# A change to a kernel

A Trainium2 kernel in raw Bass. Each change is traced through the code before it is run; then its result is given, and at the end why.

## The inputs

From the reference program:

~~~python
kernel_name = 'mk_seq_postln_d1_jaxref_r8_310f0e'
~~~

The reference program's inputs, by name, type and shape:

~~~text
L0_attn_x: float32 [16, 512, 128]
L0_attn_Wq: float32 [128, 128]
L0_attn_Wk: float32 [128, 128]
L0_attn_Wv: float32 [128, 128]
L0_attn_Wo: float32 [128, 128]
L0_attn_G1: float32 [128, 8]
L0_attn_G2: float32 [8, 128]
L0_attn_gamma: float32 [128]
L0_attn_beta: float32 [128]
L0_attn_theta: float32 [16, 1, 8]
L0_ffn_router_w: float32 [8, 128]
L0_ffn_rg: float32 [8, 128, 512]
L0_ffn_ru: float32 [8, 128, 512]
L0_ffn_rd: float32 [8, 512, 128]
L0_ffn_sg: float32 [128, 1024]
L0_ffn_su: float32 [128, 1024]
L0_ffn_sd: float32 [1024, 128]
~~~

## The kernel

This version passes the check below. Parts that the changes do not touch are left out, as marked.

~~~python
import concourse.bass as bass
from concourse import mybir
from contextlib import ExitStack
f32 = mybir.dt.float32
f32r = mybir.dt.float32r
bf16 = mybir.dt.bfloat16
i32 = mybir.dt.int32
u32 = mybir.dt.uint32
ALU = mybir.AluOpType
ACT = mybir.ActivationFunctionType
AX = mybir.AxisListType
P = 128
# ... lines 13 to 20 stand in the diff
SLOTS = E * CAP
RW = D + 3
NT = B * S
NOWHERE = 4.0 * NT
CT = CAP // P
LATE = 5
NB = 6
FIRST_LATE = B - 1 - LATE
EARLY = B - LATE
GROUPS = [(0, 4), (4, 4), (8, 2)]
# ... lines 31 to 36 left out
def build(nc, x, wqk, wvg, g1t, g2, wo, gamma, beta, theta, rwt, rg, ru, rd, sg, su, sd, out):
    x_v = x.rearrange("b (c p) d -> b p c d", p=P)
    out_v = out.rearrange("b (c p) d -> b p c d", p=P)
    ctx = ExitStack()
    with ctx:
        def sb(name, shape, dt=f32):
            return ctx.enter_context(nc.sbuf_tensor(name, shape, dt))
        def sem(name):
            return ctx.enter_context(nc.semaphore(name))
        xg_d = nc.dram_tensor("dispatched_rows", [SLOTS, RW], f32, kind="Internal").ap()
        sum_d = nc.dram_tensor("summed_rows", [NT, D], f32, kind="Internal").ap()
# ... lines 48 to 54 stand in the diff
        bits = sb("bits", [P, 8])
        cosine = sb("cosine", [P, 1])
        iota8 = sb("iota8", [P, 2 * NC, 8])
        eoff = sb("eoff", [P, NC, 8])
        minus_half = sb("minus_half", [P, 8])
        gam = sb("gam", [P, D])
        bet = sb("bet", [P, D])
        empty = sb("empty", [P, CT * RW])
        zeros = sb("zeros", [P, D])
        theta_s = sb("theta_s", [P, 2])
        phase = sb("phase", [P, 2])
        table = sb("table", [P, 2, S])
# ... lines 67 to 69 left out
        xgT_lo = sb("xgT_lo", [P, 2, CAP], f32r)
        we_hi = sb("we_hi", [P, 2, 2, FR], f32r)
        we_lo = sb("we_lo", [P, 2, 2, FR], f32r)
        wqk_hi, wqk_lo = we_hi[:, 1, 0], we_lo[:, 1, 0]
        wvg_hi, wvg_lo = we_hi[:, 1, 1, 0:2 * D], we_lo[:, 1, 1, 0:2 * D]
        warm = sb("warm", [P, 1])
        xin = sb("xin", [P, 2, NC, D])
        xb = sb("xb", [P, 2, NC, D])
        xhi = xgT_hi[:, 1, 0:2 * S].rearrange("p (i n) -> p i n", i=2)
        xlo = xgT_lo[:, 1, 0:2 * S].rearrange("p (i n) -> p i n", i=2)
# ... lines 80 to 89 stand in the diff
        y2 = sb("y2", [P, NC, D])
        pos_n = y2[:].rearrange("p c d -> p (c d)")
        wv = sb("wv", [P, NC, D])
        s1 = sb("s1", [P, NC, D])
        before_f, g1t_s, g2_s = wv[:, 0], s1[0:8, 0], s1[0:8, 1]
        x1 = sb("x1", [P, 2, NC, RW])
        x1T = sb("x1T", [P, S])
        st = sb("st", [P, NC, 6])
        mv = sb("mv", [P, NC, 2])
        mv2 = sb("mv2", [P, NC, 2])
# ... lines 100 to 121 left out
        sf = sb("sf", [P, 2, S])
        xs = empty[:, 0:2 * S].rearrange("p (i c d) -> p i c d", i=2, c=NC)
        def flat(t):
            axes = "abcdef"[:len(t.shape) - 1]
            return t[:].rearrange(f"p {' '.join(axes)} -> p ({' '.join(axes)})")
        xg = flat(QM)[:, 0:2 * CT * RW].rearrange("p (e j d) -> p e j d", e=2, j=CT)
        ye = flat(VP)[:, 0:2 * CT * D].rearrange("p (e j d) -> p e j d", e=2, j=CT)
        wraw = flat(QT).rearrange("p (e g n) -> p e g n", e=2, g=2)
        wd = flat(KT)[:, 0:2 * FR].rearrange("p (e f d) -> p e f d", e=2, f=FR // P)
        he = sb("he", [P, 2, FR // P, S])
# ... lines 132 to 138 stand in the diff
        goal_i = sb("goal_i", [P, 2, CT], i32)
        mv3 = sb("mv3", [P, NB, NC, 2])
        minus_mean = sb("minus_mean", [P, NB, NC])
        rs3 = sb("rs3", [P, NB, NC])
        shift = sb("shift", [P, NB, NC])
        EB2 = ctx.enter_context(nc.psum_tensor("energy_banks", [P, 2, 512], f32))
        banks = [ctx.enter_context(nc.psum_tensor(f"bank{i}", [P, 512], f32)) for i in range(6)]
        PB, OB, SBK, GB, UB = banks[0:2], banks[2], banks[3], banks[4], banks[5]
        EB = [EB2[:, 0], EB2[:, 1], GB, UB]
        ld_w = sem("weights_loaded"); ld_q = sem("wqk_loaded"); ld_g = sem("wv_g1_g2_loaded"); ld_t = sem("theta_loaded"); z_vp = sem("values_cleared"); z_qm = sem("q_by_head_cleared"); ld_x = sem("x_loaded"); c_pool = sem("pool_constants"); c_id = sem("identity")
        c_dve = sem("dve_constants"); c_sin = sem("table_ready"); c_g = sem("g1g2_product"); c_warm = sem("act_table_warm")
        pe_xT = sem("x_transposed")
        pe_qk = sem("qk_projected")
        pe_vg = sem("vg_projected")
# ... lines 153 to 159 stand in the diff
        pe_lg = sem("logits")
        pe_gt = sem("shared_gate")
        pe_up = sem("shared_up")
        pe_dn = sem("shared_down")
        a_x1h = sem("x1hi_ready"); v_x1l = sem("x1lo_ready"); a_sf = sem("shared_silu"); v_h = sem("shared_hidden"); v_xs = sem("shared_added")
        pe_pos = sem("positions")
        a_xhi = sem("xhi_ready"); a_silu = sem("silu_ready"); a_v = sem("v_ready"); a_th = sem("gate_ready")
        a_kt = sem("kt_ready"); a_out = sem("out_copied"); a_x1T = sem("x1T_ready"); a_tw = sem("route_tanh")
        v_xlo = sem("xlo_ready"); v_qk = sem("qk_turned"); v_mask = sem("energies_masked"); v_S = sem("state_masked")
        v_y = sem("gated"); v_bn = sem("stats"); v_ag = sem("moments"); v_ve = sem("variance_eps"); v_ln = sem("ln_steps")
        v_x1 = sem("x1_ready"); v_lg = sem("logits_copied"); v_rt = sem("route_steps"); v_M = sem("choices_ready")
        v_gap = sem("gap_ready"); v_slot = sem("slots_ready"); v_pos = sem("positions_read")
        v_e0 = sem("first_expert_noted"); v_tok = sem("tokens_noted")
        v_M2 = sem("mean_square_steps"); v_P = sem("slot_steps")
        g_xb = sem("x_beta"); g_r1 = sem("rstd1"); g_r2 = sem("rstd2")
        g_sc = sem("rows_dispatched")
        g_qm = (sem("q_by_head_first"), sem("q_by_head_second"))
        sp_x1 = sem("sums_stored"); xs_free = sem("sums_kept")
        e_ld = sem("expert_weights_loaded"); e_ldx = sem("expert_rows_loaded"); e_xT = sem("e_transposed"); e_gt = sem("e_gate"); e_gu = sem("e_up"); e_dn = sem("e_down")
        e_hi = sem("e_xhi"); e_lo = sem("e_xlo"); e_silu = sem("e_silu"); e_h = sem("e_hidden"); e_y = sem("e_copied")
        e_w = sem("e_weights_split"); s_ld = sem("shared_loaded"); s_w = sem("shared_split")
        e_ix = sem("e_goal_steps"); e_goal = sem("e_goals")
        e_sc = (sem("e_scattered_even"), sem("e_scattered_odd"))
        m_ld = [sem(f"m_loaded{i}") for i in range(NB)]; m_st = [sem(f"m_stored{i}") for i in range(NB)]
        m_x1 = sem("m_x1_loaded"); m_x1T = sem("m_x1_transposed"); m_a = sem("m_x1T_ready")
        m_s = sem("m_shift"); sp_x1b = sem("x1_stored")
        m_bn = sem("m_stats"); m_ag = sem("m_moments"); m_ve = sem("m_variance_eps"); m_r = sem("m_rstd"); m_o = sem("m_normed")
        def need(eng, s, value):
            if value > 0:
                eng.wait_ge(s, value)
# ... lines 190 to 203 left out
        def position_bank(b):
            if no_ffn(b):
                return GB[:, 0:8 * NC]
            return SBK[:, P:P + 8 * NC]
# ... lines 208 to 224 left out
        def _(sp):
# ... lines 226 to 228 left out
            for dst, src in [(g1t_s, g1t), (g2_s, g2), (sq[:, 1, 0:D], wvg)]:
                sp.dma_start(dst, src).then_inc(ld_g, 16)
            for dst, src in [(bet[:], beta.rearrange("(o d) -> o d", o=1).broadcast_to([P, D])), (wo_s[:], wo), (rwt_s[:], rwt),
                             (gam[:], gamma.rearrange("(o d) -> o d", o=1).broadcast_to([P, D]))]:
# ... lines 233 to 238 left out
            sp.wait_ge(c_pool, 1)
# ... lines 240 to 247 left out
            def step(b, par):
# ... lines 249 to 256 left out
                    for dst in (sum_b[b - 2], x1_d[n - 1]):
                        sp.dma_start(dst.rearrange("p (c d) -> p c d", c=NC), x1[:, par, :, 0:D]).then_inc(sp_x1b, 16)
                    need(sp, sp_x1b, 32 * n)
                def keep_sum(q):
                    need(sp, v_xs, q + 1)
                    sp.dma_start(sum_b[b - 3], xs[:, 1 - par].rearrange("p c d -> p (c d)")).then_inc(sp_x1, 16)
                    need(sp, sp_x1, 16 * (q + 1))
                    sp.sem_inc(xs_free, 1)
                if shared_turn(b - 1) is not None:
# ... lines 266 to 278 stand in the diff
                    load_weights(0, 0)
                if b == B + 1:
                    sp.wait_ge(g_sc, P * (B + 1))
                    load_rows(0, 0)
                if b == B + 1:
                    keep_sum(EARLY - 1)
            stage1(sp, step)
            sp.wait_ge(e_ldx, 16)
            load_rows(1, 1)
# ... lines 288 to 299 left out
            def load_x1(n):
                need(sp, m_x1T, n - 1)
                sp.dma_start(x1t.rearrange("p c d -> p (c d)"), x1_d[n - 1]).then_inc(m_x1, 16)
# ... lines 303 to 326 left out
        def _(gp):
            g = nc.gpsimd
            g.memset(ident[:], 0.0).then_inc(c_id, 1)
            gp.wait_ge(c_id, 1)
            g.affine_select(out=ident[:], in_=ident[:], compare_op=ALU.not_equal, fill=1.0, base=0,
                            pattern=[[-1, P]], channel_multiplier=1).then_inc(c_id, 1)
            g.memset(zeros[:], 0.0).then_inc(c_pool, 1)
            g.iota(pos_n, [[1, S]], base=0, channel_multiplier=0,
                   allow_small_or_imprecise_dtypes=True).then_inc(c_pool, 1)
            g.memset(bits[:], 1.0).then_inc(c_pool, 1)
            gp.wait_ge(c_pool, 3)
            g.affine_select(out=bits[:], in_=bits[:], compare_op=ALU.is_ge, fill=0.0, base=0,
                            pattern=[[-16, 8]], channel_multiplier=1).then_inc(c_pool, 1)
            gp.wait_ge(c_pool, 4)
            g.affine_select(out=bits[:], in_=bits[:], compare_op=ALU.is_ge, fill=0.0, base=7,
                            pattern=[[16, 8]], channel_multiplier=-1).then_inc(c_pool, 1)
            g.memset(causal[:], 1.0).then_inc(c_pool, 1)
            g.memset(before_f, 1.0).then_inc(c_pool, 1)
            g.memset(ones[:], 1.0).then_inc(c_pool, 1)
            g.memset(headmask[:], 1.0).then_inc(c_pool, 1)
            g.memset(minus_half[:], -0.5).then_inc(c_pool, 1)
            g.memset(seen[:], 0.0).then_inc(c_pool, 1)
            g.iota(iota8[:], [[0, 2 * NC], [1, 8]], base=0, channel_multiplier=0,
# ... lines 350 to 366 stand in the diff
                   allow_small_or_imprecise_dtypes=True).then_inc(c_pool, 1)
            g.iota(x1[:, 1, :, D], [[1, NC]], base=-S, channel_multiplier=NC,
                   allow_small_or_imprecise_dtypes=True).then_inc(c_pool, 1)
            g.memset(expert[:], 0.0).then_inc(c_pool, 1)
# ... lines 371 to 377 stand in the diff
            def step(b, par):
                f = b + 1
                if within(b, 1, B):
                    need(gp, v_ve, 2 * b - 1)
                    g.tensor_tensor(rs[:], ve[:], minus_half[:, 0:NC], ALU.pow).then_inc(g_r1, 1)
                if within(b, 1, B):
                    need(gp, v_ve, 2 * b)
                    g.tensor_tensor(rr[:, 1 - par], vq[:], minus_half[:].rearrange("p (a c) -> p a c", a=2),
                                    ALU.pow).then_inc(g_r2, 1)
                if within(b, -1, 14):
                    need(gp, ld_x, 16 * (f + 1))
                    need(gp, v_ln, 8 * (f - 1))
                    g.tensor_tensor(xb[:, 1 - par], xin[:, 1 - par], bet[:].unsqueeze(1).broadcast_to([P, NC, D]),
                                    ALU.add).then_inc(g_xb, 1)
                if b == 1:
                    gp.wait_ge(s_ld, 48)
                    for i in (0, 1):
                        g.tensor_copy(ws_hi[:, i], sraw[i]).then_inc(s_w, 1)
# ... lines 396 to 402 stand in the diff
                if within(b, 2, B + 1):
                    need(gp, g_sc, P * (b - 1))
                    need(gp, v_slot, b - 1)
                    need(gp, v_e0, b - 1)
                    need(gp, v_tok, b - 1)
                    need(gp, a_tw, b - 1)
                    for j in range(2 * NC):
                        g.indirect_dma_start(out=xg_d, out_offset=bass.IndirectOffsetOnAxis(ap=slot[:, par, j:j + 1], axis=0),
                                             in_=x1[:, par, j % NC, :], in_offset=None, bounds_check=SLOTS - 1,
                                             oob_is_err=False).then_inc(g_sc, 16)
            stage1(gp, step)
            gp.wait_ge(pe_vg, 2 * B)
            def split(k, kp):
                for i in (0, 1):
                    need(gp, e_ld, 48 * (k + 1))
                    g.tensor_copy(we_hi[:, kp, i], wraw[:, kp, i]).then_inc(e_w, 1)
                    need(gp, e_w, 4 * k + 2 * i + 1)
# ... lines 420 to 422 left out
            gp.wait_ge(sp_x1, 16 * EARLY)
            gp.wait_ge(sp_x1b, 32 * LATE)
            def step(e, par):
                if within(e, 0, E - 2):
                    split(e + 1, 1 - par)
                need(gp, e_goal, e + 1)
                need(gp, e_sc[1 - par], 8 * CT * (e + par))
                for n, (t0, cnt) in enumerate(GROUPS):
                    need(gp, e_y, 3 * e + n + 1)
# ... lines 432 to 435 left out
            stage2(gp, step)
            def group(g):
                for n in range(FIRST_JOB[g], FIRST_JOB[g] + len(JOBS[g])):
                    i = n % NB
                    need(gp, m_ve, 2 * (n + 1))
                    need(gp, m_o, 4 * (n - NB + 1))
                    nc.gpsimd.tensor_tensor(rs3[:, i], ve[:], minus_half[:, 0:NC], ALU.pow).then_inc(m_r, 1)
                    need(gp, m_r, n + 1)
                    nc.gpsimd.tensor_tensor(shift[:, i], minus_mean[:, i], rs3[:, i], ALU.mult).then_inc(m_s, 1)
            stage3(gp, group)
        @block.scalar
        def _(act):
            a = nc.scalar
            act.wait_ge(c_pool, 1)
            a.activation(warm[:], zeros[:, 0:1], ACT.Silu).then_inc(c_warm, 1)
            def clear(t, count):
                return a.activation(t.rearrange("p (a n) -> p a n", n=P), zeros[:].unsqueeze(1).broadcast_to([P, count // P, P]), ACT.Copy)
            clear(VP[:, 0].rearrange("p c n -> p (c n)"), 4 * 512).then_inc(z_vp, 1)
            def silu(f, par, i):
                need(act, pe_qk, 4 * f + i + 1)
                need(act, v_qk, 4 * f + i - 1)
# ... lines 457 to 459 left out
            def copy_out(b, c, par):
                need(act, pe_av, 4 * b + c + 1)
                need(act, pe_wo, b - 1)
                a.activation(oT[:, par, P * c:P * (c + 1)], OB[:, P * c:P * (c + 1)], ACT.Copy).then_inc(a_out, 1)
            def values(f, par, i):
                need(act, pe_vg, 2 * f + i + 1)
                need(act, pe_av, 4 * (f - 1))
# ... lines 467 to 479 left out
            def step(b, par):
                f, fp = b + 1, 1 - par
                front, core = within(b, -1, 14), within(b, 0, B - 1)
# ... lines 483 to 486 left out
                if b == -1:
                    clear(flat(QM)[:, 0:32 * P], 32 * P).then_inc(z_qm, 1)
# ... lines 489 to 496 left out
                    a.activation(xhi[:, 1], x1T[:], ACT.Copy).then_inc(a_x1h, 1)
                if within(b, 1, B) and not out_first:
                    copy_out(b - 1, 3, 1 - par)
                if front:
                    silu(f, fp, 0)
                shared_silu(b, 0)
                if core:
                    copy_out(b, 0, par)
                shared_silu(b, 1)
# ... lines 506 to 517 stand in the diff
                shared_silu(b, 3)
                if front:
                    silu(f, fp, 2)
                    silu(f, fp, 3)
                shared_silu(b, 4)
                if front:
                    values(f, fp, 0)
                    values(f, fp, 1)
                shared_silu(b, 5)
                if front:
                    for i in (0, 1):
                        need(act, pe_kt, 2 * f + i + 1)
                        need(act, pe_S, NS * (f - 1))
                        a.activation(Kt[:, fp, 2 * i:2 * i + 2], PB[i][:].rearrange("p (c n) -> p c n", c=2),
                                     ACT.Copy).then_inc(a_kt, 1)
                if core:
# ... lines 534 to 545 left out
            def vp_view(par, c):
                v = VP[:, par, c]
# ... lines 548 to 585 left out
            def group(g):
# ... lines 587 to 593 left out
                def shared_silu(f):
                    need(act, pe_gt, 8 * r + f + 1)
                    need(act, v_h, 8 * r + f - 1)
                    a.activation(sf[:, f % 2], (GB[:], EB2[:, 0])[f % 2], ACT.Silu).then_inc(a_sf, 1)
# ... lines 598 to 609 left out
                elif g < LATE - 1:
# ... lines 611 to 614 left out
        def _(dve):
# ... lines 616 to 618 left out
            turns = KT[:, 0]
            def link(ins):
                n_c[0] += 1
                ins.then_inc(c_dve, 1)
                dve.wait_ge(c_dve, n_c[0])
            dve.wait_ge(c_pool, 5)
            link(v.tensor_reduce(cosine[:], bits[:], AX.X, ALU.add))
            link(v.tensor_scalar(phase[:, 0:1], cosine[:], 0.25, None, ALU.mult))
            link(v.tensor_scalar(phase[:, 1:2], cosine[:], 1.5707963267948966, None, ALU.mult))
# ... lines 628 to 635 left out
            link(v.tensor_copy(wvg_hi, sq[:, 1, 0:2 * D]))
            link(v.tensor_tensor(wvg_lo, sq[:, 1, 0:2 * D], wvg_hi.bitcast(f32), ALU.subtract))
            dve.wait_ge(ld_t, 16)
            link(v.tensor_scalar(table[:, 0], pos_n, theta_s[:, 0:1], None, ALU.mult))
            link(v.tensor_scalar(table[:, 1], pos_n, theta_s[:, 1:2], None, ALU.mult))
            link(v.tensor_scalar(turns, table[:], 0.15915494309189535, phase[:, 0:1], ALU.mult, ALU.add))
            link(v.tensor_scalar(turns, turns, MAGIC, None, ALU.add))
            link(v.tensor_scalar(turns, turns, MAGIC, None, ALU.subtract))
            for part in TWO_PI:
# ... lines 645 to 651 stand in the diff
                need(dve, a_silu, 4 * f + i + 1)
                if i == 0 and f == 0:
                    dve.wait_ge(c_sin, 1)
                need(dve, pe_av, 4 * (f - 1))
                if i < 2:
                    need(dve, g_qm[1], P * (f - 1))
                activated, angles = sq[:, i % 2], table[:, i % 2]
                if i < 2:
                    activated, angles = (z.rearrange("p (g n) -> p g n", g=2) for z in (activated, angles))
# ... lines 661 to 675 stand in the diff
                    need(dve, pe_dn, q + 1)
                    need(dve, xs_free, q + 1)
                    v.tensor_tensor(xs[:, 1 - par], x1[:, 1 - par, :, 0:D],
                                    UB[:].rearrange("p (c d) -> p c d", c=NC), ALU.add).then_inc(v_xs, 1)
            def shared_hidden(b, f, q=None):
                q = shared_turn(b) if q is None else q
                if q is not None:
                    n = 8 * q + f
                    need(dve, a_sf, n + 1)
                    need(dve, pe_up, n + 1)
                    if f == 0:
                        need(dve, pe_dn, q)
                    v.tensor_tensor(hs[:, f], sf[:, f % 2], UB[:], ALU.mult).then_inc(v_h, 1)
# ... lines 689 to 695 left out
            def scale_x1(b, buf):
# ... lines 697 to 699 left out
                for c in range(NC):
                    v.tensor_scalar(x1[:, buf, c, 0:D], s1[:, c], mv2[:, c, 0:1], rr[:, buf, 0, c:c + 1],
                                    ALU.subtract, ALU.mult).then_inc(v_x1, 1)
                v.tensor_scalar(x1[:, buf, :, D], x1[:, buf, :, D], 2.0 * S, None, ALU.add).then_inc(v_tok, 1)
            def step(b, par):
                f, fp = b + 1, 1 - par
                front = within(b, -1, 14)
                back, route = within(b, 1, B), within(b, 2, B + 1)
# ... lines 708 to 727 left out
                if back:
                    need(dve, pe_wo, b)
                    need(dve, a_th, 2 * b)
                    v.scalar_tensor_tensor(y2[:].rearrange("p c d -> p (c d)"), th[:, 1 - par], 1.0, PB[0][:], ALU.add,
                                           ALU.mult).then_inc(v_y, 1)
# ... lines 733 to 747 left out
                if route:
# ... lines 749 to 756 left out
                    v.tensor_tensor(gapr[:], gap[:], rr[:, par, 1], ALU.mult).then_inc(v_gap, 1)
                    v.tensor_copy(ixf[:].rearrange("p k c -> p c k"), ix8[:, :, 0:2]).then_inc(v_M, 1)
                    need(dve, v_M, 6 * (b - 2) + 1)
                    v.tensor_tensor(oh[:], iota8[:], ixf[:].rearrange("p k c -> p (k c)").unsqueeze(2).broadcast_to([P, 2 * NC, 8]),
# ... lines 761 to 763 left out
                if back:
                    for c in range(NC):
                        v.scalar_tensor_tensor(wv[:, c], y2[:, c], mv[:, c, 0:1], gam[:], ALU.subtract,
                                               ALU.mult).then_inc(v_ln, 1)
# ... lines 768 to 770 left out
                    for c in range(NC):
                        v.scalar_tensor_tensor(s1[:, c], wv[:, c], rs[:, c:c + 1], xb[:, 1 - par, c], ALU.mult,
# ... lines 773 to 780 left out
                if back:
# ... lines 782 to 789 left out
                    v.tensor_tensor(vq[:, 1], vq[:, 1], mv2[:, :, 1], ALU.mult).then_inc(v_M2, 1)
                    need(dve, v_M2, 3 * (b - 1) + 3)
                    v.tensor_scalar(vq[:, 1], vq[:, 1], EPS_RMS, None, ALU.add).then_inc(v_ve, 1)
                if route:
                    need(dve, pe_pos, b - 1)
                    posb = position_bank(b).rearrange("p (c e) -> p c e", c=NC)
                    v.tensor_scalar(over[:], posb, float(CAP), FAR, ALU.is_ge, ALU.mult).then_inc(v_P, 1)
# ... lines 797 to 800 left out
                if route:
# ... lines 802 to 808 left out
                    for k in (0, 1):
                        v.tensor_tensor(pick[:, NC * k:NC * (k + 1)], oh[:, NC * k:NC * (k + 1)], slotv[:],
                                        ALU.mult).then_inc(v_M, 1)
# ... lines 812 to 817 left out
                if back and not no_ffn(b):
# ... lines 819 to 826 left out
            def step(e, par):
                def goals(k, kp):
                    need(dve, e_ldx, 16 * (k + 1))
                    v.tensor_scalar(second[:], xg[:, kp, :, D + 1], expert[:, 0:1], 2.0, ALU.is_equal,
                                    ALU.mult).then_inc(e_ix, 1)
                    need(dve, e_ix, 4 * k + 1)
                    v.scalar_tensor_tensor(second[:], second[:], 1.0, xg[:, kp, :, D + 2], ALU.subtract,
                                           ALU.mult).then_inc(e_ix, 1)
                    v.tensor_scalar(expert[:], expert[:], 1.0, None, ALU.add).then_inc(e_ix, 1)
                    need(dve, e_ix, 4 * k + 3)
                    v.tensor_scalar(share[:, kp], second[:], 0.5, 0.5, ALU.mult, ALU.add).then_inc(e_ix, 1)
# ... lines 838 to 841 left out
                def split(k, kp, groups):
                    for i in groups:
# ... lines 844 to 847 left out
                        cols = slice(P * t0, P * (t0 + n))
                        v.tensor_tensor(xgT_lo[:, kp, cols], PB[(3 * kp + i) % 2][:, 0:P * n],
                                        xgT_hi[:, kp, cols].bitcast(f32), ALU.subtract).then_inc(e_lo, 1)
                def group(n):
                    hp = (n + par) % 2
                    for f in range(4):
# ... lines 854 to 859 left out
                        v.tensor_tensor(he[:, hp, f, 0:w], sq[:, f % 2, 0:w], EB[2 + f % 2][:, 0:w],
                                        ALU.mult).then_inc(e_h, 1)
                def rows(n):
# ... lines 863 to 866 left out
                    v.tensor_tensor(ye[:, par, t0:t0 + cnt], (OB, SBK)[(n + par) % 2][:, 0:P * cnt].rearrange("p (t d) -> p t d", t=cnt),
                                    share[:, par, t0:t0 + cnt].unsqueeze(2).broadcast_to([P, cnt, D]), ALU.mult).then_inc(e_y, 1)
# ... lines 869 to 876 left out
                rows(0)
                group(2)
                rows(1)
                rows(2)
            stage2(dve, step)
            def group(g):
# ... lines 883 to 888 left out
                def spread(n):
# ... lines 890 to 896 left out
                    v.tensor_scalar(minus_mean[:, i], mv3[:, i, :, 0], -1.0, None, ALU.mult).then_inc(m_ve, 1)
                    v.tensor_scalar(ve[:], mv3[:, i, :, 1], EPS, None, ALU.add).then_inc(m_ve, 1)
                def hidden(f):
# ... lines 900 to 904 left out
                    v.tensor_tensor(hs[:, f], sf[:, f % 2], (UB[:], EB2[:, 1])[f % 2], ALU.mult).then_inc(v_h, 1)
# ... lines 906 to 932 left out
        def _(pe):
# ... lines 934 to 939 left out
            def project(f, i):
# ... lines 941 to 944 left out
                elif i == 1:
# ... lines 946 to 948 left out
                elif i == 2:
                    need(pe, a_silu, 4 * f + 1)
                    need(pe, v_y, f - 1)
                else:
                    need(pe, a_silu, 4 * f + 2)
                    need(pe, v_lg, f - 2)
                cols = slice(P * i, P * (i + 1))
                three(PB[bank][:], wqk_hi[:, cols], wqk_lo[:, cols], xhi[:, 0], xlo[:, 0]).then_inc(pe_qk, 1)
            def step(b, par):
# ... lines 958 to 1016 stand in the diff
                        return
                    n = 8 * q + f
                    ff = slice(P * f, P * (f + 1))
                    if f == 0:
                        need(pe, a_x1h, q + 1)
                        need(pe, v_x1l, q + 1)
                        need(pe, s_w, 4)
                        if b == B:
                            need(pe, v_pos, B)
# ... lines 1026 to 1031 left out
                def shared_down(cs, q=None):
                    q = shared_turn(b - 1) if q is None else q
                    if q is None:
                        return
                    need(pe, v_h, 8 * (q + 1))
                    for c in cs:
                        for f in range(8):
                            ins = t.matmul(UB[:, P * c:P * (c + 1)], hs[:, f, P * c:P * (c + 1)], sd_s[:, f],
                                           start=(f == 0), stop=(f == 7))
                    if NC - 1 in cs:
# ... lines 1042 to 1054 stand in the diff
                    need(pe, v_lg, b - 2)
                    for c in range(NC):
                        ins = t.transpose(PB[1][:, P * c:P * (c + 1)], x1[:, par, c, 0:D], ident[:])
                    ins.then_inc(pe_x1T, 1)
                part(0, 0)
                shared_down((0, 1))
                if front:
                    need(pe, ld_x, 16 * (f + 1))
                    need(pe, a_kt, 2 * f)
                    for c in range(NC):
                        ins = t.transpose(PB[0][:, P * c:P * (c + 1)], xin[:, fp, c], ident[:])
                    ins.then_inc(pe_xT, 1)
# ... lines 1067 to 1086 left out
                if back:
                    need(pe, a_out, 4 * b)
# ... lines 1089 to 1092 left out
                    for c in range(NC):
                        ins = t.matmul(PB[0][:, P * c:P * (c + 1)], oT[:, 1 - par, P * c:P * (c + 1)], wo_s[:],
                                       start=True, stop=True)
                    ins.then_inc(pe_wo, 1)
                if route:
                    need(pe, a_x1T, b - 1)
                    need(pe, a_silu, 4 * last(b + 1) + 2)
                    for c in range(NC):
                        ins = t.matmul(PB[1][:, 8 * c:8 * c + 8], x1T[:, P * c:P * (c + 1)], rwt_s[:], start=True, stop=True)
                    ins.then_inc(pe_lg, 1)
# ... lines 1103 to 1110 left out
                if front:
                    for i in (0, 1):
# ... lines 1113 to 1115 left out
                        for c in (0, 1):
                            tok = slice(P * (2 * i + c), P * (2 * i + c + 1))
                            ins = three_r(PB[i][:, 256 * c:256 * c + 256], tok)
                        ins.then_inc(pe_vg, 1)
                part(3, 0)
                shared_pair(5)
                if front:
                    need(pe, v_qk, 4 * f + 4)
                    for i in (0, 1):
                        need(pe, a_v, 4 * f + 2 * i + 2)
                        need(pe, a_th, 2 * f + i + 1)
                        for c in (0, 1):
                            for half in (0, 1):
                                ins = t.transpose(PB[i][:, 256 * c + P * half:256 * c + P * half + P],
                                                  KT[:, fp, half, P * (2 * i + c):P * (2 * i + c + 1)], ident[:])
                        ins.then_inc(pe_kt, 1)
                part(3, 1)
                if route:
                    need(pe, v_M, 6 * (b - 2) + 3)
                    need(pe, v_S, NS * (last(b) + 1))
# ... lines 1136 to 1138 left out
                    t.matmul(o.rearrange("p (c e) -> p c e", c=NC), ones[:], seen[:].unsqueeze(1).broadcast_to([P, NC, 8]),
# ... lines 1140 to 1146 left out
                if b == B + 1:
                    for f in TILES_B1:
                        shared_pair(f, EARLY - 1)
                shared_pair(7)
                if b >= B:
                    for f in (TILES_B, TILES_END)[b - B]:
                        shared_pair(f, EARLY - 1)
                    if b == B + 1:
                        shared_down(range(NC), EARLY - 1)
            def three_r(dst, tok):
# ... lines 1157 to 1164 stand in the diff
                need(pe, m_x1, 16 * n)
                for c in range(NC):
                    ins = t.transpose(PB[1][:, P * c:P * (c + 1)], x1t[:, c], ident[:])
                ins.then_inc(m_x1T, 1)
            def step(e, par):
                def turn_rows(k, kp, groups):
                    need(pe, e_ldx, 16 * (k + 1))
                    for i in groups:
                        t0, n = GROUPS[i]
                        bank = (3 * kp + i) % 2
                        need(pe, e_lo, 3 * k + i - 1)
                        for c in range(n):
                            ins = t.transpose(PB[bank][:, P * c:P * (c + 1)], xg[:, kp, t0 + c, 0:D], ident[:])
                        ins.then_inc(e_xT, 1)
                def gate_up(n):
                    cols = slice(P * GROUPS[n][0], P * (GROUPS[n][0] + GROUPS[n][1]))
# ... lines 1181 to 1184 left out
                    for f in range(4):
                        need(pe, e_h, 12 * e + 4 * n + f - 1)
                        ff = slice(P * f, P * (f + 1))
# ... lines 1188 to 1190 left out
                def down(n):
# ... lines 1192 to 1194 left out
                    for c in range(GROUPS[n][1]):
                        for f in range(4):
                            ins = t.matmul((OB, SBK)[hp][:, P * c:P * (c + 1)], he[:, hp, f, P * c:P * (c + 1)],
                                           wd[:, par, f], start=(f == 0), stop=(f == 3))
                    ins.then_inc(e_dn, 1)
# ... lines 1200 to 1215 left out
            def group(g):
# ... lines 1217 to 1221 left out
                for f in range(8):
                    n = 8 * r + f
                    ff = slice(P * f, P * (f + 1))
                    need(pe, a_sf, n - 1)
                    three((GB[:], EB2[:, 0])[f % 2], ws_hi[:, 0, ff], ws_lo[:, 0, ff], xhi[:, 1], xlo[:, 1]).then_inc(pe_gt, 1)
# ... lines 1227 to 1229 left out
                    three((UB[:], EB2[:, 1])[f % 2], ws_hi[:, 1, ff], ws_lo[:, 1, ff], xhi[:, 1], xlo[:, 1]).then_inc(pe_up, 1)
# ... lines 1231 to 1233 left out
                for c in range(NC):
                    for f in range(8):
                        if c == 0 and f == 7:
                            need(pe, v_h, 8 * (r + 1))
                        ins = t.matmul(UB[:, P * c:P * (c + 1)], hs[:, f, P * c:P * (c + 1)], sd_s[:, f],
                                       start=(f == 0), stop=(f == 7))
                ins.then_inc(pe_dn, 1)
            stage3(pe, group)
def kernel(**inputs):
# ... lines 1243 to 1248 left out
    def doubled(w):
        w = w.reshape(D, 2, H // 2, 1, HD)
        return _np.broadcast_to(w, (D, 2, H // 2, 2, HD)).reshape(D, 2 * P)
    theta = _np.broadcast_to(d["theta"].reshape(2, H // 2, 1, HD), (2, H // 2, 2, HD)).reshape(2, P).T
    arrays = {
        "x": x, "wqk": _np.concatenate([doubled(d["Wq"]), doubled(d["Wk"])], axis=1), "wv": d["Wv"],
        "g1t": d["G1"].T, "g2": d["G2"], "wo": d["Wo"], "gamma": d["gamma"], "beta": d["beta"], "theta": theta,
        "rwt": d["router_w"].T, "rg": d["rg"], "ru": d["ru"], "rd": d["rd"], "sg": d["sg"], "su": d["su"], "sd": d["sd"],
# ... lines 1257 to 1260 left out
    args.append(nc.dram_tensor("out_x", (B, S, D), _mybir.dt.float32, kind="ExternalOutput").ap())
# ... lines 1262 to 1264 left out
~~~

## The check

Each version is built for the chip and then run in the instruction-level simulator with its race detector on. The run must end, and the outputs must be finite and agree with the reference within bounds. A version can fail by a data race, a semaphore race, a deadlock, NaN or inf, wrong values, a read of memory that it has not written, or a refusal by the build. The simulator fills memory that was never written with NaN and refuses most reads of bytes that still belong to an earlier tile.

## Change 1, to the kernel above

~~~diff
--- before.py
+++ after.py
@@ -13,8 +13,7 @@
 D = 128
 B, S = 16, 512
 NC = S // P
-T = 64
-NS = S // T - 1
+NS = NC - 1
 H, HD = 16, 8
 E, FR, FS = 8, 512, 1024
 CAP = int(1.25 * B * S / E)
@@ -48,7 +47,7 @@
         sum_b = sum_d.rearrange("(b p c) d -> b p (c d)", b=B, p=P)
         x1_d = nc.dram_tensor("x1_rows", [LATE, P, NC * D], f32, kind="Internal").ap()
         ident = sb("ident", [P, P])
-        causal = sb("causal", [P, T])
+        causal = sb("causal", [P, P])
         before = sb("before", [P, P], bf16)
         ones = sb("ones", [P, P], bf16)
         headmask = sb("headmask", [P, 2, 64])
@@ -80,10 +79,10 @@
         sq = sb("sq", [P, 2, S])
         QT = sb("QT", [P, 2, 2, 2, 2 * P])
         KT = sb("KT", [P, 2, 2, S])
-        QM = sb("QM", [P, 2, 2, 2, 2, 4, P])
+        QM = sb("QM", [P, 2, 2, 2, 4, P])
         Kt = sb("Kt", [P, 2, NC, 256])
         VP = sb("VP", [P, 2, NC, 512])
-        EM = sb("EM", [P, 2, 2, 8, T])
+        EM = sb("EM", [P, 2, 2, 2, 4, P])
         SM = sb("SM", [P, NS, 128])
         oT = sb("oT", [P, 2, S])
         th = sb("th", [P, 2, S])
@@ -132,7 +131,7 @@
         sraw = [flat(he)[:, 0:FS], flat(he)[:, FS:2 * FS]]
         hs = flat(he).rearrange("p (f n) -> p f n", n=S)
         ac = flat(QM)[:, 0:NB * NC * P].rearrange("p (i c d) -> p i c d", i=NB, c=NC)
-        x1t = flat(QM)[:, 60 * P:64 * P].rearrange("p (c d) -> p c d", c=NC)
+        x1t = flat(QM)[:, 24 * P:28 * P].rearrange("p (c d) -> p c d", c=NC)
         expert = sb("expert", [P, 1])
         second = sb("second", [P, CT])
         share = sb("share", [P, 2, CT])
@@ -153,7 +152,6 @@
         pe_kt = sem("k_by_token")
         pe_E = sem("energies")
         pe_S = sem("state_summed")
-        pe_av0 = sem("first_block_out")
         pe_av = sem("attention_out")
         pe_wo = sem("wo_projected")
         pe_x1T = sem("x1_transposed")
@@ -266,13 +264,13 @@
                     keep_sum(shared_turn(b - 1))
                 if within(b, -1, 14):
                     if b == -1:
-                        sp.wait_ge(z_qm, 2)
+                        sp.wait_ge(z_qm, 1)
                     need(sp, v_qk, 4 * b + 6)
-                    need(sp, pe_E, 8 * b)
                     for g2 in (0, 1):
+                        need(sp, pe_E, 16 * b + 8 * g2 + 8)
                         for h in range(8):
                             rows = slice(16 * h, 16 * h + 16)
-                            sp.dma_start(QM[rows, 1 - par, g2, :, :, h % 4].rearrange("p t c n -> p (t c) n"),
+                            sp.dma_start(QM[rows, g2, :, :, h % 4].rearrange("p t c n -> p (t c) n"),
                                          QT[rows, 1 - par, g2].rearrange("p t (c n) -> p (t c) n", c=2)).then_inc(g_qm[g2], 16)
                 if b == B:
                     sp.wait_ge(pe_av, 4 * B)
@@ -350,17 +348,16 @@
                    allow_small_or_imprecise_dtypes=True).then_inc(c_pool, 1)
             g.iota(eoff[:], [[0, NC], [CAP, 8]], base=0, channel_multiplier=0,
                    allow_small_or_imprecise_dtypes=True).then_inc(c_pool, 1)
-            for n, rows in ((13, slice(0, T)), (14, slice(T, P))):
-                gp.wait_ge(c_pool, n)
-                g.affine_select(out=causal[rows], in_=causal[rows], compare_op=ALU.is_ge, fill=0.0, base=0,
-                                pattern=[[1, T]], channel_multiplier=-1).then_inc(c_pool, 1)
-            gp.wait_ge(c_pool, 15)
+            gp.wait_ge(c_pool, 13)
+            g.affine_select(out=causal[:], in_=causal[:], compare_op=ALU.is_ge, fill=0.0, base=0,
+                            pattern=[[1, P]], channel_multiplier=-1).then_inc(c_pool, 1)
+            gp.wait_ge(c_pool, 14)
             g.affine_select(out=before_f, in_=before_f, compare_op=ALU.is_gt, fill=0.0, base=0,
                             pattern=[[1, P]], channel_multiplier=-1).then_inc(c_pool, 1)
             hm = headmask[:].rearrange("p t (h j) -> p t h j", h=8)
             g.affine_select(out=hm, in_=hm, compare_op=ALU.is_ge, fill=0.0, base=0,
                             pattern=[[0, 2], [-16, 8], [0, 8]], channel_multiplier=1).then_inc(c_pool, 1)
-            gp.wait_ge(c_pool, 17)
+            gp.wait_ge(c_pool, 16)
             g.affine_select(out=hm, in_=hm, compare_op=ALU.is_ge, fill=0.0, base=15,
                             pattern=[[0, 2], [16, 8], [0, 8]], channel_multiplier=-1).then_inc(c_pool, 1)
             g.iota(x1[:, 0, :, D], [[1, NC]], base=-2 * S, channel_multiplier=NC,
@@ -371,7 +368,7 @@
             gp.wait_ge(c_sin, 1)
             g.memset(VP[:, 1], 0.0).then_inc(c_pool, 1)
             g.memset(empty[:], 0.0).then_inc(c_pool, 1)
-            gp.wait_ge(c_pool, 23)
+            gp.wait_ge(c_pool, 22)
             g.memset(empty[:].rearrange("p (j w) -> p j w", w=RW)[:, :, D:D + 1], NOWHERE).then_inc(c_pool, 1)
             xg_r = xg_d.rearrange("(e p j) d -> e p (j d)", e=E, p=P)
             gp.wait_ge(ld_w, 4 * 16)
@@ -396,7 +393,7 @@
                         gp.wait_ge(s_w, 2 * i + 1)
                         g.tensor_tensor(ws_lo[:, i], sraw[i], ws_hi[:, i].bitcast(f32), ALU.subtract).then_inc(s_w, 1)
                 if b in (0, 1):
-                    gp.wait_ge(c_pool, 24)
+                    gp.wait_ge(c_pool, 23)
                     gp.wait_ge(g_qm[1], P * (b + 1))
                     for e in range(b * E // 2, (b + 1) * E // 2):
                         gp.dma_start(xg_r[e], empty[:]).then_inc(g_sc, 16)
@@ -506,12 +503,11 @@
                 if front:
                     silu(f, fp, 1)
                 if b == -1:
-                    clear(flat(QM)[:, 32 * P:64 * P], 32 * P).then_inc(z_qm, 1)
                     act.wait_ge(c_dve, 18)
                     a.activation(table[:], table[:], ACT.Sin).then_inc(c_sin, 1)
                     act.wait_ge(z_vp, 1)
                 if b == 0:
-                    act.wait_ge(c_pool, 22)
+                    act.wait_ge(c_pool, 21)
                 shared_silu(b, 2)
                 if core:
                     copy_out(b, 1, par)
@@ -645,7 +641,7 @@
                 link(v.scalar_tensor_tensor(table[:], turns, -part, table[:], ALU.mult, ALU.add))
             link(v.tensor_scalar(table[:], table[:], phase[:, 1:2], PI_IN, ALU.add, ALU.min))
             link(v.tensor_scalar(table[:], table[:], -PI_IN, None, ALU.max))
-            dve.wait_ge(c_pool, 21)
+            dve.wait_ge(c_pool, 20)
             link(v.tensor_copy(before[:], before_f))
             def turn(f, fp, i):
                 dst = QT[:, fp, :, i] if i < 2 else KT[:, fp, i % 2]
@@ -661,15 +657,15 @@
                 v.tensor_tensor(dst, activated, angles, ALU.mult).then_inc(v_qk, 1)
             def mask(b, par, c, i):
                 if within(b, 0, B - 1):
-                    need(dve, pe_E, 8 * b + 2 * c + i + 1)
-                    need(dve, pe_av, 4 * b + c - 1)
-                    v.tensor_tensor(EM[:, c % 2, i], EB2[:, i].rearrange("p (h n) -> p h n", h=8),
-                                    causal[:].unsqueeze(1).broadcast_to([P, 8, T]), ALU.mult).then_inc(v_mask, 1)
-                    k = 2 * c + i
-                    if k < NS:
-                        need(dve, pe_S, NS * b + k + 1)
-                        need(dve, pe_av, 4 * (b - 1) + (k + 1) // 2 + 1)
-                        v.tensor_tensor(SM[:, k], SBK[:, 0:128], headmask[:].rearrange("p t n -> p (t n)"),
+                    for r in (0, 1):
+                        need(dve, pe_E, 16 * b + 4 * c + 2 * i + r + 1)
+                        need(dve, pe_av, 4 * b + c - 1)
+                        v.tensor_tensor(EM[:, c % 2, i, r], EB2[:, r].rearrange("p (h n) -> p h n", h=4),
+                                        causal[:].unsqueeze(1).broadcast_to([P, 4, P]), ALU.mult).then_inc(v_mask, 1)
+                    if i == 0 and c < NS:
+                        need(dve, pe_S, NS * b + c + 1)
+                        need(dve, pe_av, 4 * (b - 1) + c + 2)
+                        v.tensor_tensor(SM[:, c], SBK[:, 0:128], headmask[:].rearrange("p t n -> p (t n)"),
                                         ALU.mult).then_inc(v_S, 1)
             def shared_add(par, q):
                 if q is not None:
@@ -958,59 +954,45 @@
                 f, fp = b + 1, 1 - par
                 front, core = within(b, -1, 14), within(b, 0, B - 1)
                 back, route = within(b, 1, B), within(b, 2, B + 1)
-                def energies(c):
+                def energies(c, i):
+                    if c == 0 and i == 0:
+                        need(pe, v_qk, 4 * b + 4)
+                    if c % 2 == 0 and i == 0:
+                        need(pe, g_qm[c // 2], P * (b + 1))
+                    need(pe, v_mask, 16 * b + 4 * c + 2 * i)
+                    for r in (0, 1):
+                        rows = slice(64 * r, 64 * r + 64)
+                        t.matmul(EB2[:, r], KT[rows, par, i, P * c:P * (c + 1)],
+                                 QM[rows, c // 2, i, c % 2], start=True, stop=True).then_inc(pe_E, 1)
+                def state(c):
+                    if c == NS:
+                        return
                     if c == 0:
-                        need(pe, v_qk, 4 * b + 4)
-                    if c % 2 == 0:
-                        need(pe, g_qm[c // 2], P * (b + 1))
-                    need(pe, v_mask, 8 * b + 2 * c)
-                    for t2 in (0, 1):
-                        for s in (0, 1):
-                            tok = slice(T * s, T * (s + 1))
-                            for r in (0, 1):
-                                rows = slice(64 * r, 64 * r + 64)
-                                ins = t.matmul(EB2[T * s:T * (s + 1), r, 256 * t2:256 * t2 + 256],
-                                               KT[rows, par, t2, P * c + T * s:P * c + T * (s + 1)],
-                                               QM[rows, par, c // 2, t2, c % 2, :, tok], start=True, stop=True)
-                                if t2 == 1 and s == 1:
-                                    ins.then_inc(pe_E, 1)
-                def state(c, i):
-                    k = 2 * c + i
-                    if k == NS:
-                        return
-                    if k == 0:
                         need(pe, a_kt, 2 * b + 2)
                         need(pe, a_v, 4 * b + 4)
                         if b <= FIRST_LATE + 2:
                             need(pe, v_pos, b)
-                    need(pe, v_S, NS * b + k)
-                    tok = slice(T * i, T * (i + 1))
+                    need(pe, v_S, NS * b + c)
                     for half in (0, 1):
-                        ins = t.matmul(SBK[:, T * half:T * half + T], Kt[tok, par, c, P * half:P * half + P],
-                                       v_rows(par, c, half, tok), start=(k == 0 and half == 0), stop=True,
+                        ins = t.matmul(SBK[:, 64 * half:64 * half + 64], Kt[:, par, c, P * half:P * half + P],
+                                       v_rows(par, c, half), start=(c == 0 and half == 0), stop=True,
                                        skip_group_check=True)
                     ins.then_inc(pe_S, 1)
-                def attend(b, par, c, s):
-                    if s == 0:
-                        need(pe, a_out, 4 * b + c)
-                        need(pe, v_S, NS * b + 2 * c)
-                        need(pe, v_mask, 8 * b + 2 * c + 2)
-                    else:
-                        need(pe, v_S, NS * b + 2 * c + 1)
-                        need(pe, pe_av0, 4 * b + c + 1)
-                    tok = slice(P * c + T * s, P * c + T * (s + 1))
-                    keys = slice(T * s, T * (s + 1))
-                    k = 2 * c + s
+                def attend(b, par, c):
+                    need(pe, a_out, 4 * b + c)
+                    need(pe, v_S, NS * b + c)
+                    need(pe, v_mask, 16 * b + 4 * c + 4)
+                    tok = slice(P * c, P * (c + 1))
                     for half in (0, 1):
-                        if k > 0:
-                            t.matmul(OB[T * half:T * half + T, tok], SM[:, k - 1, T * half:T * half + T],
-                                     QT[:, par, c // 2, half, P * (c % 2) + T * s:P * (c % 2) + T * (s + 1)], start=True, stop=False)
+                        if c > 0:
+                            t.matmul(OB[64 * half:64 * half + 64, tok], SM[:, c - 1, 64 * half:64 * half + 64],
+                                     QT[:, par, c // 2, half, P * (c % 2):P * (c % 2) + P], start=True, stop=False)
                     for i in range(4):
                         for j in range(4):
                             h = 4 * j + i
-                            ins = t.matmul(OB[32 * j:32 * j + 32, tok], VP[keys, par, c, 32 * h:32 * h + 32],
-                                           EM[keys, c % 2, h % 8 // 4, h // 8 * 4 + h % 4], start=(k == 0 and i == 0), stop=(i == 3))
-                    ins.then_inc((pe_av0, pe_av)[s], 1)
+                            ins = t.matmul(OB[32 * j:32 * j + 32, tok], VP[:, par, c, 32 * h:32 * h + 32],
+                                           EM[:, c % 2, h // 8, h % 8 // 4, h % 4], start=(c == 0 and i == 0), stop=(i == 3))
+                    ins.then_inc(pe_av, 1)
                 def shared_pair(f, q=None):
                     q = shared_turn(b) if q is None else q
                     if q is None:
@@ -1042,13 +1024,13 @@
                         ins.then_inc(pe_dn, 1)
                 def part(c, s):
                     if core:
+                        energies(c, s)
                         if s == 0:
-                            energies(c)
-                        state(c, s)
-                    if c > 0 and core:
-                        attend(b, par, c - 1, s)
-                    elif c == 0 and back:
-                        attend(b - 1, 1 - par, 3, s)
+                            state(c)
+                    if s == 1 and c > 0 and core:
+                        attend(b, par, c - 1)
+                    elif s == 1 and c == 0 and back:
+                        attend(b - 1, 1 - par, 3)
                 def turn_x1():
                     need(pe, v_x1, 4 * (b - 1))
                     need(pe, a_kt, 2 * last(b) + 2)
@@ -1157,8 +1139,8 @@
                 t.matmul(dst, xhi[:, 0, tok], wvg_hi, start=True, stop=False)
                 t.matmul(dst, xhi[:, 0, tok], wvg_lo, start=False, stop=False)
                 return t.matmul(dst, xlo[:, 0, tok], wvg_hi, start=False, stop=True)
-            def v_rows(par, c, half, tok):
-                v = VP[tok, par, c]
+            def v_rows(par, c, half):
+                v = VP[:, par, c]
                 return bass.AP(tensor=v.tensor, offset=v.offset + 256 * half, ap=[list(v.ap[0]), [128, 2], [40, 4], [1, 8]])
             stage1(pe, step)
             def turn_late(n):
~~~

### Trace

1. The diff, hunk by hunk.
 - `NS = NC - 1`: 7 becomes 3, and `T` goes.
 - `causal` becomes [128,128].
 - `QM` loses its parity axis (8192 to 4096 words), `EM` grows from 2048 to 4096 words, and `SM` follows `NS`.
 - `x1t` moves to 24P:28P of `QM`.
 - `pe_av0` goes.
 - SP: `z_qm` 1, and a `pe_E` wait per `g2`.
 - Pool: a single select on `causal`; `c_pool` numbers fall by one (Pool, ACT, DVE).
 - ACT: the second `QM` clear goes.
 - DVE: `mask` makes two products per call, with state only at `i == 0`.
 - PE: `energies(c, i)`, `state(c)`, `attend(b, par, c)`, `part` and `v_rows` are rewritten.

2. Space and aliases. Per partition, `QM` saves 16 KiB, `SM` saves 2 KiB, `EM` costs 8 KiB and `causal` costs 256 B, so SBUF use falls. CAP = 1280 and CT = 10, so `xg` takes 2·10·131 = 2620 words of the 4096. `ac` takes 6·4·128 = 3072 = 24P, and `x1t` occupies 3072 to 3584. All fit; `x1t` touches neither `ac` nor `xg`. The one remaining clear, `flat(QM)[:, 0:32 * P]`, covers exactly all 4096 words, so `z_qm` reaching 1 means a fully zeroed `QM`.

3. Pool counts. In order: zeros 1, pos_n 2, bits 3 to 5, causal 6, before_f 7, ones 8, headmask 9, minus_half 10, seen 11, iota8 12, eoff 13, causal select 14, before_f select 15, hm 16 and 17, x1 iotas 18 and 19, expert 20, VP 21, empty 22, NOWHERE 23. The new waits are 13, 14, 16, 22 and 23 on Pool, 21 on ACT (VP parity 1 cleared) and 20 on DVE. Each names its intended event. The select keeps n - p >= 0, the inclusive causal triangle with keys on partitions.

4. Does single-buffered `QM` get overwritten while it is still read? Each `energies` call gives `pe_E` 2; a batch makes 8 calls, so 16. SP at step b waits `16 * b + 8 * g2 + 8`. For g2 = 0 that is energies of c = 0 and 1, the only readers of `QM[rows, 0]`. For g2 = 1 it is 16b+16, all of batch b. At b = -1 the values are 0 and -8+8, so nothing is waited beyond `z_qm`. At b = 7: 120 and 128. At b = 14: 232 and 240. The increments sit on the matmuls themselves, which the Trainium skill says complete in program order.

5. Are the new bytes there before the read? `need(pe, g_qm[c // 2], P * (b + 1))` asks for 8 DMAs of 16 per batch, 128 = P. The next batch's DMAs on the same semaphore start only after energies that passed this wait, so increments of two batches cannot mix. Zero blocks outside each head's 16 rows are never written by the DMAs, so they persist across batches.

6. Layout. `QM[rows, g2, :, :, h % 4]` is (t, c, n), matching the source. `energies` takes K rows 64r, half i and `QM[rows, c // 2, i, c % 2]`, N = 4·128 = 512 fp32, one bank. `mask` stores into `EM[:, c % 2, i, r]`, and `attend` reads `EM[:, c % 2, h // 8, h % 8 // 4, h % 4]`: (t, r, head in group). For h = 13 that is t = 1, r = 1, slot 1, which agrees.

7. PSUM banks of energies. Row tile 0 writes only `EB2[:, 0]`, row tile 64 only `EB2[:, 1]`, so two row tiles never share a bank. `need(pe, v_mask, 16 * b + 4 * c + 2 * i)` is all earlier masks: before (2,1) of batch 0, 10 products, i.e. five calls. DVE waits `16 * b + 4 * c + 2 * i + r + 1`, so reading bank 0 while PE writes bank 1 is permitted.

8. EM reuse. Mask c waits `pe_av` 4b+c-1, which is attend c-2, the last reader of that parity. For c = 0 this is attend(b-1,2), for c = 1 attend(b-1,3). The latter sits in `part(0, 1)` behind energies(0,1), which needs only mask(0,0). No cycle there.

9. State. `state(c)` waits `NS * b + c`, the previous copy out of `SBK`, closing both the bank conflict and the overwrite. `start` only at c = 0, half 0 clears the bits; half 1 finds them clear and overwrites its own columns; c = 1 and 2 accumulate. `SM[:, c]` waits `4 * (b - 1) + c + 2`, i.e. attend c+1 of the previous batch, its reader. The total per batch is 3, matching `NS * (f - 1)` in ACT and `NS * (last(b) + 1)` for the position bank.

10. Attend. `OB` is guarded by `a_out` 4b+c, `SM` by `v_S` NS·b+c, and EM by 16b+4c+4. For c > 0 the two state matmuls start on quadrants 0-1 and 2-3, then four products add to each quadrant. For c = 0, `i == 0` starts each quadrant. Earlier columns lose only their bits, not data. One K = 128 product replaces the two 64-key halves and the extra state: the same sum. `v_rows` now spans 128 keys, the same as `Kt[:, par, c]`.

11. Can the later `energies(c, 1)` deadlock? Formerly state(c,1) in `part(c, 1)` already waited for the state product in mask(c,0), and mask(c,1) already waited for `pe_S` from `part(c, 1)`, for every pair but (3,1). So only mask(3,1) gains a dependence, on `part(3, 1)`. Before that part PE runs `shared_pair(5)` and waits for `v_qk` 4f+4, `a_v` and `a_th`. A deadlock would need DVE to place mask(3,1) before turn(f,3) or the shared product that PE needs. That DVE ordering is left out and cannot be settled.

12. Does SP's longer block close a cycle? SP step b now holds until energies(3,1) of step b. The printed `keep_sum` and row stores stand before that block; PE in step b takes `g_qm` from SP's step b-1. DVE's `turn` waits `g_qm[1]` at P·(f-1), i.e. DMAs of batch b-1, issued in SP step b-2. Pool at b = 0 and 1 waits for P and 2P, issued in SP steps -1 and 0. No printed cycle.

13. Weighing. No printed line yields a race, a wrong count or an unwritten read. The riskiest new access is the DMA into single-buffered `QM`, closed by `need(sp, pe_E, 16 * b + 8 * g2 + 8)`. The residual risk is the unprinted place of mask(3,1) on DVE, where a failure would be a deadlock. The forecast is that it will pass.

Verdict before the run: it passes the check (chance of passing: 80 in 100).

### Result

The version passed the check. It also gave the right result on a Trainium2 chip.

## Why change 1 passed

A near version deadlocked:

~~~text
DeadlockException: Deadlock detected!
simulate(): machine quiescent with 17 timeline(s) still parked — deadlock:
  core 0 I-1710: parked on SemWait { wait: SyncWait { sync_type: semaphore, id: 141, ant_name: Some("qk_turned"), wait_mode: sem_ge_imm, wait_value: Some(1), wait_reg: None }, receive_overhead_ns: 8 }
  core 0 I-3385: parked on SemWait { wait: SyncWait { sync_type: semaphore, id: 107, ant_name: Some("pool_constants"), wait_mode: sem_ge_imm, wait_value: Some(21), wait_reg: None }, receive_overhead_ns: 7 }
[cut]
~~~

From that version to this one (the hunks that bear on the fault; one other is left out):

~~~diff
--- before.py
+++ after.py
@@ -349,8 +349,8 @@
             g.iota(eoff[:], [[0, NC], [CAP, 8]], base=0, channel_multiplier=0,
                    allow_small_or_imprecise_dtypes=True).then_inc(c_pool, 1)
-            gp.wait_ge(c_pool, 14)
+            gp.wait_ge(c_pool, 13)
             g.affine_select(out=causal[:], in_=causal[:], compare_op=ALU.is_ge, fill=0.0, base=0,
                             pattern=[[1, P]], channel_multiplier=-1).then_inc(c_pool, 1)
-            gp.wait_ge(c_pool, 15)
+            gp.wait_ge(c_pool, 14)
             g.affine_select(out=before_f, in_=before_f, compare_op=ALU.is_gt, fill=0.0, base=0,
                             pattern=[[1, P]], channel_multiplier=-1).then_inc(c_pool, 1)
@@ -358,5 +358,5 @@
             g.affine_select(out=hm, in_=hm, compare_op=ALU.is_ge, fill=0.0, base=0,
                             pattern=[[0, 2], [-16, 8], [0, 8]], channel_multiplier=1).then_inc(c_pool, 1)
-            gp.wait_ge(c_pool, 17)
+            gp.wait_ge(c_pool, 16)
             g.affine_select(out=hm, in_=hm, compare_op=ALU.is_ge, fill=0.0, base=15,
                             pattern=[[0, 2], [16, 8], [0, 8]], channel_multiplier=-1).then_inc(c_pool, 1)
@@ -369,5 +369,5 @@
             g.memset(VP[:, 1], 0.0).then_inc(c_pool, 1)
             g.memset(empty[:], 0.0).then_inc(c_pool, 1)
-            gp.wait_ge(c_pool, 23)
+            gp.wait_ge(c_pool, 22)
             g.memset(empty[:].rearrange("p (j w) -> p j w", w=RW)[:, :, D:D + 1], NOWHERE).then_inc(c_pool, 1)
             xg_r = xg_d.rearrange("(e p j) d -> e p (j d)", e=E, p=P)
@@ -394,5 +394,5 @@
                         g.tensor_tensor(ws_lo[:, i], sraw[i], ws_hi[:, i].bitcast(f32), ALU.subtract).then_inc(s_w, 1)
                 if b in (0, 1):
-                    gp.wait_ge(c_pool, 24)
+                    gp.wait_ge(c_pool, 23)
                     gp.wait_ge(g_qm[1], P * (b + 1))
                     for e in range(b * E // 2, (b + 1) * E // 2):
@@ -642,5 +642,5 @@
             link(v.tensor_scalar(table[:], table[:], phase[:, 1:2], PI_IN, ALU.add, ALU.min))
             link(v.tensor_scalar(table[:], table[:], -PI_IN, None, ALU.max))
-            dve.wait_ge(c_pool, 21)
+            dve.wait_ge(c_pool, 20)
             link(v.tensor_copy(before[:], before_f))
             def turn(f, fp, i):
~~~

The easiest place to break was the `c_pool` numbering. Removing one of the two `causal` selects removes one increment, so every later threshold moves down by one. Recounted from the printed code, `zeros` through `eoff` give 13 and the `causal` select gives 14.

The near version kept `gp.wait_ge(c_pool, 14)` in front of the select that itself makes the 14th increment. Only Pool raises `c_pool` in the printed lines, so Pool stops at 13 for ever. The passing line is `gp.wait_ge(c_pool, 13)`. The waits for 17, 23 and 24 would each have blocked as well, since only 16, 22 and 23 increments precede them.

The message shows a park on "pool_constants" at 21. That is DVE's `dve.wait_ge(c_pool, 21)`, which 13 cannot meet. DVE then never reaches `turn`, so "qk_turned" stays at 0. The park at 1 is likely ACT's `need(act, v_qk, 4 * f + i - 1)` with f = 0, i = 2. Pool's own park is not among the printed lines.

The deciding rule comes from the code: a wait must be met by increments that do not lie behind it.

The trace in hindsight. Step 3 decided it: it counted every `c_pool` increment and matched the waits 13, 14, 16, 22, 23, 21 and 20. That is exactly where the near version failed.

Step 4 has a slip: "At b = -1 the values are 0 and -8+8". `16 * b + 8 * g2 + 8` gives -8 for g2 = 0 and 0 for g2 = 1; neither causes a wait, so the conclusion stands.

Step 11's "only mask(3,1) gains a dependence" misses one: on PE `part(3, 1)` now also waits for mask(3,0), through `need(pe, v_mask, 16 * b + 4 * c + 2 * i)`, which the old `part(3, 1)` did not. Steps 11 and 12 rested partly on left-out lines, the place of mask(3,1) on DVE above all. The pass settles that doubt: no deadlock came in the simulator, and the chip gave the right result. Step 13 named the `QM` DMA as the riskiest access; its `pe_E` wait does close it.

To carry over. When a change removes an instruction that increments a running semaphore, recount every later threshold on that semaphore across all engines. Check first any wait whose missing increment would come from the same engine behind that wait.
